# A change to a kernel

A Trainium2 kernel in Tile for eight cores. Each change is traced through the code before it is run; then its result is given, and at the end why.

## The inputs

From the reference program:

~~~python
kernel_name = 'mk_prb_d1_jaxref_r4_e43d69'
_drawn_inputs = setup_float32
def setup_float32(seed: int=0):
    np.random.seed(seed)
    _w = jnp.asarray
    def _L0_attn_setup():
        import jax, jax.numpy as jnp
        import numpy as np
        import math
        D_MODEL = 256
        NUM_HEADS = 16
        D_HEAD = D_MODEL // NUM_HEADS
        N_FREQ = D_HEAD // 2 + 1
        COMPRESSION_RATIO = 0.5
        def _spectral_filter(t, mask):
            tf = jnp.fft.rfft(t, axis=-1)
            tf = tf * mask
            return jnp.fft.irfft(tf, n=t.shape[-1], axis=-1).astype(t.dtype)
        key = jax.random.key(0)
        k_x, k_qkv, k_out, k_b, k_m = jax.random.split(key, 5)
        B, S = (2, 512)
        x = jax.random.normal(k_x, (B, S, D_MODEL), dtype=jnp.float32)
        w_qkv = jax.random.normal(k_qkv, (D_MODEL, 3 * D_MODEL), dtype=jnp.float32) / math.sqrt(D_MODEL)
        w_out = jax.random.normal(k_out, (D_MODEL, D_MODEL), dtype=jnp.float32) / math.sqrt(D_MODEL)
        b_out = jax.random.normal(k_b, (D_MODEL,), dtype=jnp.float32) * 0.01
        init_logit = math.log(COMPRESSION_RATIO / (1.0 - COMPRESSION_RATIO))
        mask_logits = init_logit + 0.1 * jax.random.normal(k_m, (N_FREQ,), dtype=jnp.float32)
        return {'x': x, 'w_qkv': w_qkv, 'w_out': w_out, 'b_out': b_out, 'mask_logits': mask_logits}
    _L0_attn_in = _L0_attn_setup()
    def _L0_ffn_setup():
        import jax, jax.numpy as jnp
        import numpy as np
        import math
        BETA = 0.9
        THRESHOLD = 1.0
        NUM_STEPS = 5
        ALPHA = 2.0
        @jax.custom_vjp
        def spike_fn(u):
            return (u > 0).astype(u.dtype)
        def _spike_fwd(u):
            return (spike_fn(u), u)
        def _spike_bwd(u, g):
            s = jnp.pi / 2.0 * ALPHA * u
            return (g * (ALPHA / 2.0) / (1.0 + s * s),)
        spike_fn.defvjp(_spike_fwd, _spike_bwd)
        key = jax.random.key(0)
        k1, k2, k3 = jax.random.split(key, 3)
        n_embd = 256
        x = jax.random.normal(k1, (4, 512, n_embd), dtype=jnp.float32)
        W_fc = jax.random.normal(k2, (4 * n_embd, n_embd), dtype=jnp.float32) / math.sqrt(n_embd)
        W_proj = jax.random.normal(k3, (n_embd, 4 * n_embd), dtype=jnp.float32) / math.sqrt(4 * n_embd)
        return {'x': x, 'W_fc': W_fc, 'W_proj': W_proj}
    _L0_ffn_in = _L0_ffn_setup()
    _d = {'L0_attn_x': _L0_attn_in['x'], 'L0_attn_w_qkv': _L0_attn_in['w_qkv'], 'L0_attn_w_out': _L0_attn_in['w_out'], 'L0_attn_b_out': _L0_attn_in['b_out'], 'L0_attn_mask_logits': _L0_attn_in['mask_logits'], 'L0_ffn_W_fc': _L0_ffn_in['W_fc'], 'L0_ffn_W_proj': _L0_ffn_in['W_proj']}
    _x0 = _d['L0_attn_x']
    _d['L0_attn_x'] = jax.random.normal(jax.random.fold_in(jax.random.key(0), 1), (2, 2048, 256), dtype=_x0.dtype)
    del _x0
    return _d
def setup_float32(seed=0):
    import zlib
    import numpy as np
    out = dict(_drawn_inputs(seed))
    spreads = {}
    factors = {'L0_attn_b_out': 7.009, 'L0_attn_mask_logits': 35.705}
    for name, (base, spread) in spreads.items():
        noise = np.random.default_rng([zlib.crc32(name.encode()), seed]).standard_normal(out[name].shape)
        drawn = base * np.exp(spread * noise) if base else spread * noise
        out[name] = jnp.asarray(drawn.astype(out[name].dtype))
    for name, factor in factors.items():
        out[name] = (out[name] * factor).astype(out[name].dtype)
    return out
def setup_inputs():
    return {k: jnp.asarray(v).astype(jnp.bfloat16) for k, v in setup_float32(0).items()}
~~~

## The kernel

This version passes the check below.

~~~python
import math
from contextlib import ExitStack
import ml_dtypes
import numpy as np
import concourse.bass as bass
import concourse.tile as tile
from concourse import mybir
from concourse.kernels.custom_comms.operand import DstId, remote_transfer
from concourse.libnrt import (
    PhysicalAddress,
    get_dma_mask_from_physical,
    logical_to_physical_core_id,
)
BF = mybir.dt.bfloat16
F32 = mybir.dt.float32
I16 = mybir.dt.int16
ALU = mybir.AluOpType
ACTF = mybir.ActivationFunctionType
ET = mybir.EngineType
P = 128
SC = 128.0 / math.log(2.0)
BIAS3 = math.log(3.0) + 0.0011
ONES2 = float(np.array([0x3F803F80], np.uint32).view(np.float32)[0])
GROUPS = [list(range(8))]
SAFE = 60.0
def input_shard_spec():
    return {"L0_attn_x": ("core_a", ("core_b", "hbm"), None)}
def _consts():
    k = np.arange(P)
    ident = np.eye(P, dtype=np.float32)
    sel = np.zeros((P, P), np.float32)
    for m in range(P):
        sel[(m // 32) * 32 + 16 + m % 16, m] = 1.0
    blk = (k[:, None] // 16 == k[None, :] // 16)
    even = ((k // 16) % 2 == 0)[None, :]
    heads = (k[:, None] // 16 == np.arange(32)[None, :] % 8)
    cbf = np.concatenate([ident, sel, blk & even, blk & ~even, heads], 1).astype(np.float32)
    f = np.arange(9)[:, None]
    ang = 2 * np.pi * f * (k % 16)[None, :] / 16
    w = np.full((9, 1), 2.0)
    w[0] = w[8] = 1.0
    gw = w / 64.0 * SC
    cs = np.concatenate([np.cos(ang), np.sin(ang), np.cos(ang) * gw, np.sin(ang) * gw], 1).astype(np.float32)
    return cbf, cs
def _spike_count(y):
    f = np.float32
    m, c = f(0), 0
    for _ in range(5):
        m = f(f(f(0.9) * m) + y) - (f(1) if m - f(1) > 0 else f(0))
        c += m - f(1) > 0
    return c
def _spike_thresholds():
    out = []
    for j in range(1, 6):
        lo, hi = np.float32(0), np.float32(4)
        while np.nextafter(lo, hi) < hi:
            mid = np.float32((np.float64(lo) + np.float64(hi)) / 2)
            if mid == lo or mid == hi:
                break
            lo, hi = (mid, hi) if _spike_count(mid) < j else (lo, mid)
        out.append(float(lo))
    return out
def _phys(arm, logical):
    return logical_to_physical_core_id(logical, arm.node_id_4, trn_type="TRN2")
def _pick(ps, pd, n, taken):
    free = get_dma_mask_from_physical(ps, pd) & ~taken
    got = [e for e in range(16) if free >> e & 1][:n]
    assert len(got) == n
    return sum(1 << e for e in got)
def kernel(tc, ins, outs):
    nc = tc.nc
    out = outs[0]
    x = ins["L0_attn_x"]
    cbf_np, cs_np = _consts()
    with ExitStack() as es:
        cp = es.enter_context(tc.sbuf_pool(name="const", bufs=1))
        sp = es.enter_context(tc.sbuf_pool(name="work", bufs=2))
        pp = es.enter_context(tc.sbuf_pool(name="probs", bufs=24))
        ps = es.enter_context(tc.psum_pool(name="ps", bufs=1))
        pv = es.enter_context(tc.psum_pool(name="pv", bufs=2))
        es.enter_context(tc.manual_schedule(engines={ET.PE, ET.Activation, ET.DVE, ET.SP, ET.Pool}))
        def A1():
            return pv.tile([P, 512], F32, name="acc")
        def S():
            return sbank[int(next(sorder))]
        def SB():
            return S()[:].bitcast(BF)
        sbank = [ps.tile([P, 2, 512], F32, name="s" + str(k)) for k in range(3)]
        sorder = iter("012" + "01201201201201021021201201210210212012012102102012012021012012102102102120120120120101202100210210210210212012012120120120120120120120210210210212")
        def evac(dst, src, eng="D"):
            if eng == "A":
                nc.scalar.copy(dst, src)
            else:
                nc.vector.tensor_copy(dst, src)
        x_sb = cp.tile([P, 4, 256], BF, name="x_sb")
        xv = x[0].rearrange("(p t) d -> p t d", p=P)
        ml = cp.tile([9, 1], BF, name="ml")
        wqkv = cp.tile([P, 2, 768], BF, name="wqkv")
        cbf = cp.tile([P, 544], BF, name="cbf")
        cs = cp.tile([9, 512], F32, name="cs")
        wfc = cp.tile([P, 8, 256], BF, name="wfc")
        wpr = cp.tile([P, 2, 1024], BF, name="wpr")
        b_sb = cp.tile([P, 256], BF, name="b_sb")
        wo = cp.tile([P, 4, 256], BF, name="wo")
        wqv = ins["L0_attn_w_qkv"].rearrange("(k p) n -> p k n", p=P)
        nc.sync.dma_start(out=x_sb[:, 0:2], in_=xv[:, 0:2])
        nc.scalar.dma_start(out=ml[:], in_=ins["L0_attn_mask_logits"].rearrange("(p o) -> p o", o=1))
        nc.scalar.preload_act_table_set("natural_log_exp_and_others")
        nc.sync.dma_start(out=cbf[:], in_=nc.inline_tensor(cbf_np.astype(ml_dtypes.bfloat16), name="c_bf")[:])
        nc.sync.dma_start(out=wqkv[:, :, 0:256], in_=wqv[:, :, 0:256])
        nc.sync.dma_start(out=cs[:], in_=nc.inline_tensor(cs_np, name="c_cs")[:])
        nc.sync.dma_start(out=wqkv[:, :, 256:768], in_=wqv[:, :, 256:768])
        nc.sync.dma_start(out=x_sb[:, 2:4], in_=xv[:, 2:4])
        nc.sync.dma_start(out=wfc[:], in_=ins["L0_ffn_W_fc"].rearrange("(f p) d -> p f d", p=P))
        nc.sync.dma_start(out=wpr[:], in_=ins["L0_ffn_W_proj"].rearrange("(k p) f -> p k f", p=P))
        nc.sync.dma_start(out=b_sb[:], in_=ins["L0_attn_b_out"].rearrange("(o d) -> o d", o=1).broadcast_to([P, 256]))
        ident = cbf[:, 0:P]
        sel = cbf[:, P : 2 * P]
        heads = cbf[:, 4 * P : 4 * P + 32]
        warm = cp.tile([P, 512], BF, name="warm")
        nc.vector.memset(warm[:], 0.0)
        warm_ps = S()
        def warmup(n):
            for _ in range(n):
                nc.tensor.matmul(warm_ps[:, 0, :], lhsT=warm[:, 0:P], rhs=warm[:], start=True, stop=True)
        warmup(8)
        every = cp.tile([P, 8, 4, 256], BF, name="every")
        vaug = cp.tile([P, 4, 4, 16, 32], BF, name="vaug")
        def vaug_ones(s):
            nc.gpsimd.memset(vaug[:, s].rearrange("p t h i -> p (t h i)").bitcast(F32)
                             .rearrange("p (a i) -> p a i", i=16)[:, :, 8:16], ONES2)
        vaug_ones(0)
        kvo = cp.tile([P, 2048], BF, name="kvo")
        kvr = cp.tile([P, 3, 2048], BF, name="kvr")
        peaks = cp.tile([P, 8, 2], F32, name="peaks")
        cc = es.enter_context(tc.collective(replica_groups=GROUPS, shared_outs=[kvr[:], every[:], peaks[:]], sems=7))
        st = cp.tile([P, 4, 6], F32, name="st")
        mv = cp.tile([P, 4, 2], F32, name="mv")
        lnv = cp.tile([P, 4], F32, name="lnv")
        rstd = cp.tile([P, 4], F32, name="rstd")
        xn = cp.tile([P, 4, 256], BF, name="xn")
        xnT = cp.tile([P, 2, 512], BF, name="xnT")
        def stats(h):
            for t in (2 * h, 2 * h + 1):
                nc.vector.bn_stats(st[:, t, :], x_sb[:, t, :])
            for t in (2 * h, 2 * h + 1):
                nc.vector.bn_aggr(mv[:, t, :], st[:, t, :])
        eps = cp.tile([P, 1], F32, name="eps")
        nc.vector.memset(eps[:], 1e-5)
        def rs(h):
            sl = slice(2 * h, 2 * h + 2)
            nc.scalar.activation(lnv[:, sl], mv[:, sl, 1], ACTF.Ln, bias=eps[:, 0:1])
            nc.scalar.activation(rstd[:, sl], lnv[:, sl], ACTF.Exp, scale=-0.5)
        def norm(h):
            for t in (2 * h, 2 * h + 1):
                nc.vector.tensor_scalar(xn[:, t, :], x_sb[:, t, :], mv[:, t, 0:1], rstd[:, t : t + 1], ALU.subtract, ALU.mult)
        nl = cp.tile([9, 1], F32, name="nl")
        m2 = cp.tile([9, 1], F32, name="m2")
        acs = cp.tile([9, 2 * P], F32, name="acs")
        bd = cp.tile([P, 2, P], BF, name="bd")
        wqT = cp.tile([P, 4, P], BF, name="wqT")
        wq2 = cp.tile([P, 2, 512], BF, name="wq2")
        stats(0)
        nc.vector.tensor_scalar(nl[:], ml[:], -1.0, 44.0, ALU.mult, ALU.min)
        nc.scalar.activation(m2[:], nl[:], ACTF.Exp)
        nc.scalar.activation(m2[:], m2[:], ACTF.Ln, bias=1.0)
        nc.scalar.activation(m2[:], m2[:], ACTF.Exp, scale=-2.0)
        nc.vector.tensor_scalar(acs[:], cs[:, 2 * P : 4 * P], m2[:, 0:1], None, ALU.mult)
        rs(0)
        norm(0)
        wqT_ps = pv.tile([P, 1024], BF, name="acc")
        for hf in range(2):
            for kd in range(2):
                nc.tensor.transpose(wqT_ps[:, (hf * 2 + kd) * P : (hf * 2 + kd + 1) * P],
                                    wqkv[:, kd, hf * P : (hf + 1) * P], ident)
        nc.scalar.copy(wqT[:].rearrange("p a b -> p (a b)"), wqT_ps[:, 0:512])
        warmup(1)
        bd_ps = S()
        for j in range(2):
            nc.tensor.matmul(bd_ps[:, 0, 0:P], lhsT=acs[:, j * P : (j + 1) * P], rhs=cs[:, j * P : (j + 1) * P],
                             start=j == 0, stop=j == 1)
        for par in range(2):
            nc.vector.tensor_tensor(bd[:, par, :], bd_ps[:, 0, 0:P], cbf[:, (2 + par) * P : (3 + par) * P], ALU.mult)
        stats(1)
        def wq2_half(hf):
            w_ps = A1()
            for kd in range(2):
                nc.tensor.matmul(w_ps[:, kd * 256 : (kd + 1) * 256], lhsT=wqT[:, hf * 2 + kd, :],
                                 rhs=bd[:].rearrange("p a b -> p (a b)"), start=True, stop=True)
            evac(wq2[:, :, hf * 256 : (hf + 1) * 256], w_ps[:].rearrange("p (k n) -> p k n", k=2), "A" if hf == 0 else "D")
        def xT(h):
            x_ps = pv.tile([P, 1024], BF, name="acc")
            for kd in range(2):
                for t in range(2):
                    nc.tensor.transpose(x_ps[:, kd * 256 + t * P : kd * 256 + (t + 1) * P],
                                        xn[:, 2 * h + t, kd * P : (kd + 1) * P], ident)
            evac(xnT[:, :, h * 256 : (h + 1) * 256], x_ps[:, 0:512].rearrange("p (k n) -> p k n", k=2), "A" if h == 0 else "D")
        def kv(s, lo, hi):
            return kvo[:, lo:hi] if s == 0 else kvr[:, s - 1, lo:hi]
        qT = cp.tile([P, 4, 512], BF, name="qT")
        def kproj(hf, lo, n):
            k_ps = A1()[:] if lo or hf else S()[:, 0, :]
            for kd in range(2):
                nc.tensor.matmul(k_ps[:, 0:n], lhsT=wqkv[:, kd, 256 + hf * P : 256 + (hf + 1) * P],
                                 rhs=xnT[:, kd, lo : lo + n], start=kd == 0, stop=kd == 1)
            evac(kvo[:, hf * 512 + lo : hf * 512 + lo + n], k_ps[:, 0:n])
        def qproj(qds, h, eng="D"):
            q_ps = (A1()[:] if h == 0 else S()[:, 0, :]).rearrange("p (a b) -> p a b", b=256)
            n = len(qds)
            for i, qd in enumerate(qds):
                for kd in range(2):
                    nc.tensor.matmul(q_ps[:, i, :], lhsT=wq2[:, kd, qd * P : (qd + 1) * P],
                                     rhs=xnT[:, kd, h * 256 : (h + 1) * 256], start=kd == 0, stop=kd == 1)
            evac(qT[:, qds[0] : qds[0] + n, h * 256 : (h + 1) * 256], q_ps[:, 0:n, :], eng)
        def vproj(h):
            v_ps = A1()
            for t in range(2):
                for kd in range(2):
                    nc.tensor.matmul(v_ps[:, t * 256 : (t + 1) * 256],
                                     lhsT=xnT[:, kd, (2 * h + t) * P : (2 * h + t + 1) * P], rhs=wqkv[:, kd, 512:768],
                                     start=kd == 0, stop=kd == 1)
            evac(kvo[:, 1024 + h * 512 : 1536 + h * 512], v_ps[:])
        def vaug_fill(s):
            nc.gpsimd.tensor_copy(
                vaug[:, s, :, :, 0:16],
                kv(s, 1024, 2048).rearrange("p (t h i) -> p t h i", t=4, h=16))
        QS = ((0, 256), (256, 128), (384, 128))
        KT = (2, 4, 4)
        probs = {}
        dve_units = [4, 6, 9, 12, 15, 18, 19, 21, 24, 26, 28, 31, 34, 35, 37, 39, 41, 43, 45, 47, 48, 51, 53, 55, 58, 60, 62]
        pool_products = [12, 18, 19, 21, 24, 26, 28, 34, 35, 37, 39, 41, 53, 55, 58]
        def scores(u, i):
            h, qd, s, tp = u
            hf = qd // 2
            q0, qn = QS[h]
            rest = None
            for a in range(2):
                sc = S()
                for k in range(KT[h]):
                    t = KT[h] * tp + k
                    for b in range(2):
                        g = 2 * a + b
                        nc.tensor.matmul(sc[:, b, k * qn : (k + 1) * qn],
                                         lhsT=kv(s, hf * 512 + t * P, hf * 512 + (t + 1) * P)[32 * g : 32 * g + 32],
                                         rhs=qT[32 * g : 32 * g + 32, qd, q0 : q0 + qn],
                                         start=True, stop=True, tile_position=(32 * g, 0))
                if a == 0 and i in dve_units:
                    tt = pp.tile([P, 2, 512], BF, name="T", bufs=3)
                    ee = pp.tile([P, 2, 512], BF, name="E", bufs=6)
                    mm = pp.tile([P, 2, 512], BF, name="M", bufs=6)
                    nc.vector.tensor_scalar(tt[:].bitcast(I16), sc[:], 16384.0, 0.0, ALU.add, ALU.max)
                    probs[u, a] = [ee, mm]
                    rest = (tt, ee, mm)
                else:
                    pt = pp.tile([P, 2, 512], BF, name="pt", bufs=14)
                    nc.scalar.activation(pt[:], sc[:], ACTF.Exp, bias=BIAS3, scale=1.0 / SC)
                    probs[u, a] = [pt]
            def split():
                if rest is not None:
                    tt, ee, mm = rest
                    nc.vector.tensor_scalar(mm[:].bitcast(I16), tt[:].bitcast(I16), 0x7F, 0x3F00, ALU.bitwise_and, ALU.bitwise_or)
                    nc.vector.tensor_scalar(ee[:].bitcast(I16), tt[:].bitcast(I16), 0x7F80, None, ALU.bitwise_and)
                    (nc.gpsimd if i in pool_products else nc.vector).tensor_tensor(mm[:], tt[:], mm[:], ALU.mult)
            return split
        acc = {}
        idle = {5: 0, 6: 0, 7: 1, 8: 0, 9: 0, 10: 0, 11: 1, 13: 0, 14: 0, 15: 4, 16: 1, 17: 0, 18: 1, 20: 0, 22: 3, 23: 0, 24: 1, 25: 0, 26: 0, 27: 1, 28: 0, 29: 0, 30: 1, 31: 1, 32: 1, 33: 1, 34: 3, 35: 0, 36: 1, 37: 0, 38: 1, 39: 0, 40: 1, 41: 1, 43: 1, 44: 1, 45: 0, 46: 1, 47: 0, 48: 0, 49: 0, 50: 4, 51: 1, 52: 0, 53: 0, 55: 1, 56: 1, 57: 0, 58: 0, 59: 0, 60: 0, 61: 0, 62: 4, 63: 0}
        def akey(u):
            h, qd = u[0], u[1]
            return (h, qd // 2)
        npv = {}
        def pvmm(u, i):
            h, qd, s, tp = u
            key = akey(u)
            qn = QS[h][1]
            if key not in acc:
                acc[key] = pv.tile([P, 2, qn], F32, name="acc")
            npv.setdefault(key, 0)
            first, last = npv[key] == 0, npv[key] == (15 if h == 0 else 7)
            ops = []
            for k in range(KT[h]):
                for n in range(2):
                    for g in range(4):
                        lst = probs[u, g // 2]
                        if n < len(lst):
                            ops.append((g, KT[h] * tp + k, lst[n][:, g % 2, k * qn : (k + 1) * qn]))
            seen = [0] * 4
            total = [sum(1 for o in ops if o[0] == g) for g in range(4)]
            for g, t, rhs in ops:
                hd = (qd // 2) * 8 + 2 * g + qd % 2
                nc.tensor.matmul(acc[key][32 * g : 32 * g + 32, qd % 2, :], lhsT=vaug[:, s, t, hd, :], rhs=rhs,
                                 start=first and seen[g] == 0, stop=last and seen[g] == total[g] - 1,
                                 tile_position=(0, 32 * g))
                seen[g] += 1
            if not last:
                for _ in range(idle.get(i, 2) - (max(total) > KT[h])):
                    for m in range(256 // qn):
                        for g in range(4):
                            nc.tensor.matmul(acc[key][32 * g : 32 * g + 32, qd % 2, :], lhsT=warm[:, 0:32],
                                             rhs=warm[:, 0:qn], start=False, stop=False, tile_position=(0, 32 * g))
            npv[key] += 1
        onorm = cp.tile([P, 4, 512], BF, name="onorm")
        later = {}
        def finish(key, i):
            final = i is None
            h, hf = key
            q0, qn = QS[h]
            o = sp.tile([P, 2, qn], BF, name="o")
            r = sp.tile([P, 2, qn], F32, name="r")
            evac(o[:], acc[key][:])
            def inverse():
                d_ps = S()
                nc.tensor.matmul(d_ps[:, 0, 0 : 2 * qn], lhsT=sel, rhs=o[:].rearrange("p a b -> p (a b)"), start=True, stop=True)
                nc.scalar.activation(r[:].rearrange("p a b -> p (a b)"), d_ps[:, 0, 0 : 2 * qn], ACTF.Ln)
                nc.scalar.activation(r[:], r[:], ACTF.Exp, scale=-1.0)
                eng = nc.vector if final else nc.gpsimd
                eng.tensor_tensor(onorm[:, 2 * hf : 2 * hf + 2, q0 : q0 + qn], o[:], r[:], ALU.mult)
            if final:
                inverse()
            else:
                later.setdefault(i + 3, []).append(inverse)
        base = cp.tile([P, 4, 256], F32, name="base")
        wfcT = cp.tile([P, 2, 1024], BF, name="wfcT")
        wprT = cp.tile([P, 8, 256], BF, name="wprT")
        hT = cp.tile([P, 8, 512], BF, name="hT")
        def f_wfc(kd):
            tp = SB()
            for f in range(8):
                nc.tensor.transpose(tp[:, 0, f * P : (f + 1) * P], wfc[:, f, kd * P : (kd + 1) * P], ident)
            evac(wfcT[:, kd, :], tp[:, 0, :])
        def f_wpr(kd):
            tp = SB()
            for f in range(8):
                nc.tensor.transpose(tp[:, 0, f * P : (f + 1) * P], wpr[:, kd, f * P : (f + 1) * P], ident)
            evac(wprT[:, :, kd * P : (kd + 1) * P], tp[:, 0, :].rearrange("p (f b) -> p f b", f=8))
        def f_h(h, p, eng, bank):
            hp = A1()[:] if bank == "A" else S()[:, 0, :]
            sl = slice(256 * h, 256 * h + 256)
            for b in range(2):
                f = 2 * p + b
                for kd in range(2):
                    nc.tensor.matmul(hp[:, b * 256 : (b + 1) * 256], lhsT=wfcT[:, kd, f * P : (f + 1) * P], rhs=xnT[:, kd, sl],
                                     start=kd == 0, stop=kd == 1)
            hr = sp.tile([P, 2, 256], F32, name="hr")
            nc.vector.tensor_scalar(hr[:], hp.rearrange("p (a b) -> p a b", a=2), 0.0, None, ALU.max)
            (nc.vector if eng == "D" else nc.gpsimd).tensor_tensor(hT[:, 2 * p : 2 * p + 2, sl], hr[:], hr[:], ALU.mult)
        y = cp.tile([P, 4, 256], F32, name="y")
        def f_y(h, p, bank):
            yp = A1()[:] if bank == "A" else S()[:, 0, :]
            t, d = 2 * h + p // 2, slice((p % 2) * P, (p % 2) * P + P)
            for f in range(8):
                nc.tensor.matmul(yp[:, 0:P], lhsT=hT[:, f, t * P : (t + 1) * P], rhs=wprT[:, f, d], start=f == 0, stop=f == 7)
            evac(y[:, t, d], yp[:, 0:P])
        xb = cp.tile([P, 4, 256], F32, name="xb")
        cnt = cp.tile([P, 4, 256], F32, name="cnt")
        spk = cp.tile([P, 4, 256], F32, name="spk")
        def f_xb():
            for t in range(4):
                nc.gpsimd.tensor_tensor(xb[:, t, :], x_sb[:, t, :], b_sb[:], ALU.add)
        def scan_ops(h, eng):
            def F(tl):
                return tl[:, 2 * h : 2 * h + 2, :].rearrange("p a b -> p (a b)")
            c, k, yh = F(cnt), F(spk), F(y)
            theta = _spike_thresholds()
            ops = [lambda: (nc.vector if eng == "D" else nc.gpsimd).tensor_scalar(c, yh, theta[0], None, ALU.is_gt)]
            for th in theta[1:]:
                if eng == "D":
                    ops.append(lambda th=th: nc.vector.scalar_tensor_tensor(c, yh, th, c, ALU.is_gt, ALU.add))
                else:
                    ops.append(lambda th=th: nc.gpsimd.tensor_scalar(k, yh, th, None, ALU.is_gt))
                    ops.append(lambda: nc.gpsimd.tensor_tensor(c, c, k, ALU.add))
            return ops
        def scan_end(h):
            sl = slice(2 * h, 2 * h + 2)
            nc.vector.scalar_tensor_tensor(base[:, sl, :], cnt[:, sl, :], 0.2, xb[:, sl, :], ALU.mult, ALU.add)
        def late_loads():
            wov = ins["L0_attn_w_out"].rearrange("(hf j par i) d -> j i hf par d", hf=2, j=4, par=2, i=16)
            for j in range(4):
                for hf in range(2):
                    nc.sync.dma_start(out=wo[32 * j : 32 * j + 16, 2 * hf : 2 * hf + 2, :], in_=wov[j, :, hf])
        mine = cp.tile([P, 4, 256], BF, name="mine")
        opt = {}
        def tiles(h):
            return range(QS[h][0] // P, (QS[h][0] + QS[h][1]) // P)
        def oproj(h, qds):
            if h not in opt:
                opt[h] = A1()[:] if h < 2 else S()[:, 0, :]
            for n, t in enumerate(tiles(h)):
                for qd in qds:
                    nc.tensor.matmul(opt[h][:, n * 256 : (n + 1) * 256], lhsT=onorm[:, qd, t * P : (t + 1) * P],
                                     rhs=wo[:, qd, :], start=qd == 0 and n == 0, stop=qd == 3 and n == len(tiles(h)) - 1)
        def omine(h):
            sl = slice(tiles(h)[0], tiles(h)[-1] + 1)
            nc.vector.tensor_tensor(mine[:, sl, :].rearrange("p a b -> p (a b)"), opt[h][:, 0 : 2 * QS[h][1]],
                                    base[:, sl, :].rearrange("p a b -> p (a b)"), ALU.add)
        ov = out.rearrange("b (c p t) d -> (b c) p t d", c=4, p=P)
        def send():
            pieces = (slice(0, 2), slice(2, 3), slice(3, 4))
            for arm in tc.SwitchCoreId([ET.Pool], n=512):
                me = arm.logical
                r0 = me - me % 8
                for j, sl in enumerate(pieces):
                    if me % 8 == 0:
                        cc.wait_inc(cc.sems[3 + j], 8 * 7, acquire=[every[:, 1:8, sl]])
                    else:
                        pa = PhysicalAddress.from_phys(_phys(arm, r0))
                        m = _pick(arm.pa.phys, pa.phys, 8, 0)
                        cc.remote_dma_fused([remote_transfer(
                            dst_ids=[DstId(rid=pa.rid, pnc=pa.pnc)], dma_engine_mask=m,
                            remote_sem=cc.sems[3 + j].sem, src=mine[:, sl], dst=every[:, me % 8, sl])])
            for arm in tc.SwitchCoreId([ET.SP], n=512):
                if arm.logical % 8 == 0:
                    for sl in pieces:
                        nc.sync.dma_start(out=ov[0, :, sl], in_=mine[:, sl])
                        nc.sync.dma_start(out=ov[1:8, :, sl].rearrange("r p t d -> p r t d"), in_=every[:, 1:8, sl])
        ksq = wpr[:, 0, :]
        qsq = wfc[:].rearrange("p (a c) b -> p a (c b)", a=4)
        peak = cp.tile([P, 2], F32, name="peak")
        top = cp.tile([P, 2], F32, name="top")
        topb = cp.tile([P, 2], BF, name="topb")
        top1 = cp.tile([1, 2], F32, name="top1")
        flag = cp.tile([1, 1], mybir.dt.int32, name="flag")
        def square_k():
            nc.gpsimd.tensor_tensor(ksq, kvo[:, 0:1024], kvo[:, 0:1024], ALU.mult)
        def square_q(h):
            sl = slice(256 * h, 256 * h + 256)
            nc.gpsimd.tensor_tensor(qsq[:, :, sl], qT[:, :, sl], qT[:, :, sl], ALU.mult)
        def norms_k():
            n_ps = A1()
            for g in range(4):
                nc.tensor.matmul(n_ps[32 * g : 32 * g + 32, 0:256], lhsT=heads, rhs=ksq[:, 256 * g : 256 * g + 256],
                                 start=True, stop=True, tile_position=(0, 32 * g))
            nc.vector.tensor_reduce(peak[:, 0:1], n_ps[:, 0:256], mybir.AxisListType.X, ALU.max)
        def norms_q():
            n_ps = A1()
            for g in range(4):
                nc.tensor.matmul(n_ps[32 * g : 32 * g + 32, :], lhsT=heads, rhs=qsq[:, g, :],
                                 start=True, stop=True, tile_position=(0, 32 * g))
            nc.vector.tensor_reduce(peak[:, 1:2], n_ps[:], mybir.AxisListType.X, ALU.max)
        def share_peaks():
            n = cc.remote_dma_broadcast_einops(peaks[:], peak[:], remote_sem=cc.sems[6], repeat="R p f -> S p R f")
            cc.wait_inc(cc.sems[6], n, acquire=[peaks[:]])
        def top_peaks():
            nc.vector.tensor_reduce(top[:], peaks[:].rearrange("p r f -> p f r"), mybir.AxisListType.X, ALU.max)
            nc.vector.tensor_copy(topb[:], top[:])
        def fold_peaks():
            t_ps = A1()
            for n in range(2):
                nc.tensor.matmul(t_ps[0:1, n * P : (n + 1) * P], lhsT=topb[:, n : n + 1], rhs=ident, start=True, stop=True)
            nc.vector.tensor_reduce(top1[:], t_ps[0:1, 0 : 2 * P].rearrange("p (f r) -> p f r", f=2), mybir.AxisListType.X, ALU.max)
        def decide():
            nc.vector.tensor_scalar(flag[:], top1[:, 0:1], top1[:, 1:2], (SAFE * SC) ** 2, ALU.mult, ALU.is_le)
        def exact_attention():
            sc, one = [sbank[0], sbank[2]], A1()
            oneb = one[:].bitcast(BF)
            with tc.sbuf_pool(name="exact", bufs=1) as xp:
                for hf, par in ((0, 0), (0, 1), (1, 0), (1, 1)):
                  with tc.For_i(0, 4) as t:
                      oq = xp.tile([P, 4, 32], BF, name="oq")
                      nc.vector.memset(oq[:], 0.0)
                      qs = xp.tile([P, P], BF, name="qs")
                      nc.vector.tensor_copy(qs[:], qT[:, 2 * hf + par, bass.ds(t * P, P)])
                      for g in range(4):
                          rows = slice(32 * g, 32 * g + 32)
                          for s in range(4):
                              nc.tensor.matmul(sc[s // 2][:, s % 2, :], lhsT=qs[rows, :], rhs=kv(s, hf * 512, hf * 512 + 512)[rows], start=True, stop=True, tile_position=(32 * g, 0))
                          mx = xp.tile([P, 4], F32, name="mx")
                          for n in range(2):
                              nc.vector.tensor_reduce(mx[:, n : n + 1], sc[n][:].rearrange("p a b -> p (a b)"), mybir.AxisListType.X, ALU.max)
                          nc.vector.tensor_tensor(mx[:, 2:3], mx[:, 0:1], mx[:, 1:2], ALU.max)
                          nc.vector.tensor_scalar(mx[:, 3:4], mx[:, 2:3], -1.0 / SC, None, ALU.mult)
                          pr = wfc[:].rearrange("p (a b) c -> p a (b c)", a=2)
                          for n in range(2):
                              nc.scalar.activation(pr[:, n, :], sc[n][:].rearrange("p a b -> p (a b)"), ACTF.Exp, bias=mx[:, 3:4], scale=1.0 / SC)
                          pT = wpr[:].rearrange("p a (b c) -> p a b c", b=8)
                          for n in range(2):
                              for j in range(8):
                                  nc.tensor.transpose(oneb[:, j * P : (j + 1) * P], pr[:, n, j * P : (j + 1) * P], ident)
                              nc.vector.tensor_copy(pT[:, n], oneb.rearrange("p (a b) -> p a b", a=8))
                          for k in range(16):
                              nc.tensor.matmul(one[:, 0:32], lhsT=pT[:, k // 8, k % 8, :], rhs=vaug[:, k // 4, k % 4, hf * 8 + 2 * g + par, :], start=k == 0, stop=k == 15)
                          rd = xp.tile([P, 1], F32, name="rd")
                          nc.vector.reciprocal(rd[:], one[:, 16:17])
                          nc.vector.tensor_scalar(oq[:, g, 0:16], one[:, 0:16], rd[:, 0:1], None, ALU.mult)
                      nc.tensor.transpose(oneb[:, 0:P], oq[:].rearrange("p g i -> p (g i)"), ident)
                      nc.vector.tensor_copy(onorm[:, 2 * hf + par, bass.ds(t * P, P)], oneb[:, 0:P])
            for h in range(2):
                for t in range(2):
                    for qd in range(4):
                        nc.tensor.matmul(sc[h][:, 0, t * 256 : (t + 1) * 256], lhsT=onorm[:, qd, (2 * h + t) * P : (2 * h + t + 1) * P],
                                         rhs=wo[:, qd, :], start=qd == 0 and t == 0, stop=qd == 3 and t == 1)
                nc.vector.tensor_tensor(mine[:, 2 * h : 2 * h + 2, :].rearrange("p a b -> p (a b)"), sc[h][:, 0, :],
                                        base[:, 2 * h : 2 * h + 2, :].rearrange("p a b -> p (a b)"), ALU.add)
        def exchange():
            for arm in tc.SwitchCoreId([ET.Pool], n=512):
                me = arm.logical
                for d in range(1, 4):
                    peer = me - me % 4 + (me % 4 + d) % 4
                    pa = PhysicalAddress.from_phys(_phys(arm, peer))
                    m = _pick(arm.pa.phys, pa.phys, 16, 0)
                    cc.remote_dma_fused([remote_transfer(
                        dst_ids=[DstId(rid=pa.rid, pnc=pa.pnc)], dma_engine_mask=m,
                        remote_sem=cc.sems[d - 1].sem, src=kvo[:], dst=kvr[:, d - 1])])
            vaug_fill(0)
            for s in range(1, 4):
                vaug_ones(s)
            nc.gpsimd.memset(wo[:].rearrange("p a b -> p (a b)").bitcast(F32), 0.0)
            late_loads()
            for s in range(1, 4):
                cc.wait_inc(cc.sems[s - 1], 16, acquire=[kvr[:, s - 1]])
                vaug_fill(s)
            f_xb()
        units = [(0, 2 * hf + par, 0, tp) for hf in range(2) for tp in range(2) for par in range(2)]
        units += [(0, qd, s, tp) for qd in range(4) for s in range(1, 4) for tp in range(2)]
        units += [(c, qd, s, 0) for c in (1, 2) for qd in range(4) for s in range(4)]
        fill = {
            0: [lambda: xT(1), lambda: vproj(0), lambda: kproj(0, 256, 256)],
            1: [lambda: vproj(1), lambda: kproj(1, 0, 512), lambda: exchange()],
            2: [lambda: wq2_half(1), lambda: qproj([2, 3], 0, "D")],
        }
        def add(i, fn):
            fill.setdefault(i, []).append(fn)
        add(56, lambda: scan_end(0))
        for fn in (lambda: oproj(0, range(4)), lambda: omine(0)):
            add(57, fn)
        add(60, lambda: scan_end(1))
        for fn in (lambda: oproj(1, range(4)), lambda: omine(1)):
            add(61, fn)
        add(63, lambda: oproj(2, (0, 1)))
        add(30, square_k)
        for i, fn in zip([5, 7, 23, 25], (lambda: f_wfc(0), lambda: f_wfc(1), lambda: f_wpr(0), lambda: f_wpr(1))):
            add(i, fn)
        for h, hu, he, hm, yu, ym in ((0, [10, 16, 22, 29], "DGGD", "SSSS", [32, 37, 38, 45], "AASA"),
                                      (1, [26, 28, 39, 44], "GGGG", "AAAA", [47, 49, 52, 53], "AAAA")):
            for p in range(4):
                add(hu[p], lambda h=h, p=p, he=he, hm=hm: f_h(h, p, he[p], hm[p]))
                add(yu[p], lambda h=h, p=p, ym=ym: f_y(h, p, ym[p]))
        for n, i in enumerate([6, 13]):
            add(i, lambda n=n: qproj([2 * n, 2 * n + 1], 1))
        for n, i in enumerate([23, 31]):
            add(i, lambda n=n: square_q(n))
        for i, fn in zip([33, 41], (norms_k, lambda: (norms_q(), share_peaks()))):
            add(i, fn)
        for i, fn in zip([51, 55, 58], (top_peaks, fold_peaks, decide)):
            add(i, fn)
        for h, eng, u0, step in ((0, "G", 47, 0.95), (1, "D", 54, 0.65)):
            for n, fn in enumerate(scan_ops(h, eng)):
                add(u0 + int(n * step + 1e-6), fn)
        xT(0)
        warmup(1)
        wq2_half(0)
        warmup(1)
        kproj(0, 0, 256)
        rs(1)
        norm(1)
        warmup(1)
        qproj([0], 0, "A")
        qproj([1], 0, "D")
        warmup(1)
        LAG = 3
        order = {4: 1, 5: 2, 7: 1, 8: 1, 9: 1, 10: 1, 11: 2, 12: 2, 14: 2, 15: 2, 16: 1, 17: 2, 19: 2, 20: 2, 21: 2, 22: 1, 24: 2, 25: 1, 27: 2, 28: 2, 29: 1, 30: 1, 31: 2, 33: 2, 36: 2, 37: 1, 39: 1, 40: 1, 42: 2, 44: 1, 46: 1, 47: 2, 49: 1, 50: 2, 55: 2, 59: 1, 60: 2, 62: 2}
        pend = []
        def drain_one(i):
            e = pend.pop(0)
            pvmm(e, i)
            key = akey(e)
            if npv[key] == (16 if key[0] == 0 else 8):
                finish(key, i)
        for i, u in enumerate(units):
            split = scores(u, i)
            pend.append(u)
            mode = order.get(i, 0)
            if mode:
                split()
            if mode == 2:
                while len(pend) > LAG and i >= 3:
                    drain_one(i)
            for fn in fill.get(i, []) + later.get(i, []):
                fn()
            if not mode:
                split()
            while len(pend) > LAG and i >= 3:
                drain_one(i)
        safe = nc.values_load(flag[0:1, 0:1], engines=[ET.PE, ET.Activation, ET.DVE, ET.Pool, ET.SP], min_val=0, max_val=1)
        while len(pend) > 1:
            drain_one(i)
        with tc.If(safe > 0, preferred_fallthrough_block=True) as fast:
            drain_one(None)
            oproj(2, (2, 3))
            omine(2)
            send()
        with fast.Else():
            exact_attention()
            send()
~~~

## The check

Each version is built for the chip and then run in the instruction-level simulator with its race detector on. The run must end, and the outputs must be finite and agree with the reference within bounds. A version can fail by a data race, a semaphore race, a deadlock, NaN or inf, wrong values, a read of memory that it has not written, or a refusal by the build. The simulator fills memory that was never written with NaN and refuses most reads of bytes that still belong to an earlier tile. Tile gives a tile its slot at its first write; tiles of one tag take their slots in the order in which the code first writes them, while other ready work may be reordered; a deadlock over slots is found when the kernel is built.

## Change 1, to the kernel above

~~~diff
--- before.py
+++ after.py
@@ -86,7 +86,7 @@
         def SB():
             return S()[:].bitcast(BF)
         sbank = [ps.tile([P, 2, 512], F32, name="s" + str(k)) for k in range(3)]
-        sorder = iter("012" + "01201201201201021021201201210210212012012102102012012021012012102102102120120120120101202100210210210210212012012120120120120120120120210210210212")
+        sorder = iter("012" + "012012012012010210212012012102102120120121021020120120210120121021021020120120120121021201020120120120121021020210210210210201201212010210120")
         def evac(dst, src, eng="D"):
             if eng == "A":
                 nc.scalar.copy(dst, src)
@@ -174,7 +174,6 @@
                 nc.tensor.transpose(wqT_ps[:, (hf * 2 + kd) * P : (hf * 2 + kd + 1) * P],
                                     wqkv[:, kd, hf * P : (hf + 1) * P], ident)
         nc.scalar.copy(wqT[:].rearrange("p a b -> p (a b)"), wqT_ps[:, 0:512])
-        warmup(1)
         bd_ps = S()
         for j in range(2):
             nc.tensor.matmul(bd_ps[:, 0, 0:P], lhsT=acs[:, j * P : (j + 1) * P], rhs=cs[:, j * P : (j + 1) * P],
@@ -300,6 +299,8 @@
             npv[key] += 1
         onorm = cp.tile([P, 4, 512], BF, name="onorm")
         later = {}
+        den = cp.tile([P, 2, 256], BF, name="den")
+        nc.gpsimd.memset(den[:].rearrange("p a b -> p (a b)").bitcast(F32), ONES2)
         def finish(key, i):
             final = i is None
             h, hf = key
@@ -312,12 +313,15 @@
                 nc.tensor.matmul(d_ps[:, 0, 0 : 2 * qn], lhsT=sel, rhs=o[:].rearrange("p a b -> p (a b)"), start=True, stop=True)
                 nc.scalar.activation(r[:].rearrange("p a b -> p (a b)"), d_ps[:, 0, 0 : 2 * qn], ACTF.Ln)
                 nc.scalar.activation(r[:], r[:], ACTF.Exp, scale=-1.0)
-                eng = nc.vector if final else nc.gpsimd
-                eng.tensor_tensor(onorm[:, 2 * hf : 2 * hf + 2, q0 : q0 + qn], o[:], r[:], ALU.mult)
+                nc.vector.tensor_tensor(onorm[:, 2 * hf : 2 * hf + 2, q0 : q0 + qn], o[:], r[:], ALU.mult)
+            def quotient():
+                nc.gpsimd.tensor_tensor(onorm[:, 2 * hf : 2 * hf + 2, q0 : q0 + qn], o[:], den[:, :, 0:qn], ALU.divide)
             if final:
                 inverse()
             else:
-                later.setdefault(i + 3, []).append(inverse)
+                for g in range(4):
+                    nc.sync.dma_start(out=den[32 * g : 32 * g + 16, :, 0:qn], in_=o[32 * g + 16 : 32 * g + 32])
+                later.setdefault(i + 3, []).append(quotient)
         base = cp.tile([P, 4, 256], F32, name="base")
         wfcT = cp.tile([P, 2, 1024], BF, name="wfcT")
         wprT = cp.tile([P, 8, 256], BF, name="wprT")
@@ -450,7 +454,7 @@
         def decide():
             nc.vector.tensor_scalar(flag[:], top1[:, 0:1], top1[:, 1:2], (SAFE * SC) ** 2, ALU.mult, ALU.is_le)
         def exact_attention():
-            sc, one = [sbank[0], sbank[2]], A1()
+            sc, one = [sbank[0], sbank[1]], A1()
             oneb = one[:].bitcast(BF)
             with tc.sbuf_pool(name="exact", bufs=1) as xp:
                 for hf, par in ((0, 0), (0, 1), (1, 0), (1, 1)):
~~~

### Trace

1. Hunks in order.
 - `sorder`: a new bank string for the three two-bank PSUM tiles `sbank`.
 - One `warmup(1)` before `bd_ps` is removed (PE writes to `sbank[0]`).
 - `den`, [128, 2, 256] bf16 in the `const` pool, is added with a Pool memset.
 - `inverse` is always on VectorE; a new `quotient` on Pool uses `ALU.divide`.
 - Non-final `finish` issues four SP DMAs from `o` to `den` and queues `quotient` at `i + 3`.
 - `exact_attention` takes `sbank[0], sbank[1]` instead of `sbank[0], sbank[2]`.

2. Does `next(sorder)` run dry? The S() calls are: `warm_ps`, `bd_ps` and `kproj(0, 0, 256)`, 3; 64 units of `scores` twice, 128; `qproj(..., 1)`, 2; `f_wfc` and `f_wpr`, 4; `f_h` with "SSSS", 4; `f_y` with "AASA", 1; `oproj(2)`, 1; denominators, 6 in the old version. The old total is 149. The new one has only the final `inverse`, so 144. Counted in tens, the old long string holds 149 characters (152 with "012") and the new one 144 (147 with "012"). Both leave three unused, and both the calls and the characters fell by five. `iter` need not be exhausted, so there is no StopIteration.

3. Can a new bank choice overwrite a live value? `scores`, `f_h`, `f_y`, `qproj` and the transposes each read their bank in the statements right after the matmuls, before another S() call in program order. Tile orders the next PE write after that read. The one long-lived holder is `opt[2]`, opened by `oproj(2, (0, 1))` at unit 63 and read by `omine(2)` in the fast branch. Between them stands the final `inverse` with its `d_ps = S()`. These are calls 143 and 144, long-string positions 140 and 141. The tail from position 131 is "0121201021" then "0120", which gives bank pair 1 for `opt[2]` and 0 for `d_ps`. They differ, so the partial sum survives.

4. The slow branch now writes `sbank[1]`, which by this count holds the half-built `opt[2]`. Does it destroy something needed? `exact_attention` rebuilds every row of `mine` from `sc[h]`, and `opt[2]` is read only in the other branch. Each first matmul there has `start=True`, which by the Trainium skill's PSUM page clears the bits of the bank and overwrites. `one` is from `pv`, another pool. Neither `sc` entry aliases the other.

5. Removed `warmup(1)`: its target is scratch that no one reads, and `warmup(8)` remains. `bd_ps` is on bank 1. No wait that a consumer needs goes with it.

6. `den` initial contents: the memset covers `p (a b)` = 512 bf16 = 256 fp32 words on all 128 partitions, with the bit pattern of two bf16 ones. So rows 32g+16 to 32g+31, which no DMA writes, hold 1.0 when `quotient` reads all 128 rows. No unwritten bytes are read.

7. Is the denominator in the right rows? `vaug` columns 16:32 are ones, so accumulator rows 32g+16+j hold the sum for the head in rows 32g. The old `sel` maps output m to row (m // 32) * 32 + 16 + m % 16, so row 32g+j gets row 32g+16+j. The DMA `den[32 * g : 32 * g + 16, :, 0:qn]` from `o[32 * g + 16 : 32 * g + 32]` makes the same map, [16, 2, qn] on each side; qn is 256 then 128. The `qd % 2` plane is kept.

8. Rows 32g+16.. of `onorm` used to be about 1 and are now the raw sums over 1.0. Do they reach the output? `oproj` contracts over all 128 rows with `wo`, which is memset to 0.0; `late_loads` fills only rows 32j to 32j+15. A finite sum times zero adds nothing. On the safe branch scores are bounded by `SAFE = 60`, so 2048 terms of about 3·e^60 stay far within bf16 range. The useful rows divide by a positive sum.

9. `den` has a single buffer, where `o` and `r` have two. Can a second `finish` overwrite it before the first `quotient` is written in the program? Unit e is drained at iteration e+3. Key (0, 0) ends with unit 19, so at i = 22; (0, 1) with unit 31, at 34; (1, 0) with 39, at 42; (1, 1) with 47, at 50; (2, 0) with 55, at 58. The quotients fall at 25, 37, 45, 53 and 61. Each precedes the next DMA group by at least five units. All five are below 64, so none is dropped from `later`. Key (2, 1) is finished with None and goes through `inverse`.

10. Consumers of the quotients in `onorm`: `oproj(0)` at 57 follows 25 and 37; `oproj(1)` at 61 follows 45 and 53; `oproj(2, (0, 1))` at 63 follows 61. All reads come after the writes in program order.

11. Ordering of the new accesses. SP reads `o` after the DVE evacuation; Pool reads `den` after four DMAs. By the DMA page a semaphore's full count is needed, as the queue alone does not order DMAs; Tile emits those waits from the tracked tiles. The next DMA group waits on the preceding Pool read. Could SP and Pool block each other? SP at 34 waits for Pool's quotient at 25; Pool at 37 waits for SP's DMAs at 34. Every wait points backward in program order. SP's earlier `late_loads` waits for the Pool memset of `wo` at unit 1. No cycle forms.

12. Unused `r` in the non-final case is never written, so by first-write allocation it takes no slot and the final `r` gets one. `o` has two slots and lives three units or so.

13. Operand legality: `o`, `den` and `onorm` are all SBUF bf16, starting at partition 0, so Pool may touch them. The Trainium skill does not say whether Pool's `tensor_tensor` takes divide; nothing printed forbids it. The DMAs are plain HWDGE copies, no cast. Precision: `o` was already rounded to bf16 before the old matmul with `sel`, and Ln/Exp is replaced by a division.

14. Space: growth is 1 KiB per partition; the const, work and probs tiles sum to about 196,000 bytes against roughly 212,900 usable. It fits.

15. Weighing: no failure was found. The riskiest new access is the single `den` rewritten by SP while Pool divides by it; `later.setdefault(i + 3, []).append(quotient)` with finishes eight or more units apart closes it. What remains is whether the builder accepts the Pool divide. The forecast is a pass.

Verdict before the run: it passes the check (chance of passing: 83 in 100).

### Result

The version was refused by the build.

~~~text
AssertionError: tensor_tensor on nc.gpsimd: divide with in0 dt.bfloat16, in1 dt.bfloat16 and out dt.bfloat16 has no Pool-engine datapath: with a floating-point out the Pool engine runs only pow, or add, subtract and mult on floating-point inputs (neuron-cc: NCC_IBIR766 "the Pool engine only supports pow/add/subtract/mult for float TensorTensor", or NCC_IXCG966 / NCC_IXCG083 when in0 is a 32- or 64-bit integer); use nc.vector.tensor_tensor
~~~

## Trying a fix

The message names a `tensor_tensor` on `nc.gpsimd` with `divide`, both inputs and the output bf16. Only the new line in `quotient` matches: `o`, `den` and `onorm` are all BF tiles, and its op is `ALU.divide`. For a floating-point output the message allows Pool only pow, or add, subtract and mult on float inputs. The old line ran on Pool because it multiplied `o` by the inverse in `r`; the change turned that product into a quotient and kept the engine. Step 13 left this point open. The other printed Pool `tensor_tensor` calls multiply or add, so none repeats the slip. A repair needs an engine that divides. The message names `nc.vector`, which keeps the DMA-fed denominator and needs neither a reciprocal tile nor another bf16 rounding.

~~~diff
--- before.py
+++ after.py
@@ -316,5 +316,5 @@
                 nc.vector.tensor_tensor(onorm[:, 2 * hf : 2 * hf + 2, q0 : q0 + qn], o[:], r[:], ALU.mult)
             def quotient():
-                nc.gpsimd.tensor_tensor(onorm[:, 2 * hf : 2 * hf + 2, q0 : q0 + qn], o[:], den[:, :, 0:qn], ALU.divide)
+                nc.vector.tensor_tensor(onorm[:, 2 * hf : 2 * hf + 2, q0 : q0 + qn], o[:], den[:, :, 0:qn], ALU.divide)
             if final:
                 inverse()
~~~

VectorE takes the refused division on the same SBUF operands, all starting at partition 0. Tile still makes it wait for the four DMAs, and makes the next DMAs into `den` wait for it; quotients at 25, 37, 45, 53 and 61 precede their `oproj` readers. No tile or bank is added. `S()` is called 144 times and 3 + 141 characters serve it. A fault behind the build's first refusal remains possible, but none was found. Chance of passing: 87 in 100.

The patched version stopped with an error in the simulator.

~~~text
concourse.bass_interp.WorkerFailure: Worker process crashed during simulation: 1 (exit code 1), 2 (exit code 1), 3 (exit code 1), 4 (exit code 1), 5 (exit code 1), 6 (exit code 1), 7 (exit code 1), 8 (exit code 1)
Worker 1 raised NotImplementedError: DVE TensorTensor wait:S[DMAHW2_88]>=48 out=[dt.bfloat16@onorm_195_set:[[2048, 128], [512, 2], [1, 256]]] in=[dt.bfloat16@o_2444_set:[[512, 128], [1, 512]], dt.bfloat16@den_196_set:[[512, 128], [1, 512]]] op=AluOpType.divide  update:S[DVE_88]++1 layer=timed_kernel: divide has no VectorE implementation on trn2 (neuron-cc rejects it); use GpSimd
(The other workers' errors are in this exception's `raised`, and on stderr.)
~~~

### A second try, on top of the first

The first try's patch fell short. The build's refusal is gone, but VectorE cannot run that operation either: the message says `divide` has no VectorE implementation on trn2. Worker 1 raised it for the patched line in `quotient`, with `onorm`, `o` and `den` as operands. The other workers also crashed; their errors are not printed. The new message's "use GpSimd" cannot be followed with these dtypes, since the build refused the float divide on Pool. So neither of these engines takes `ALU.divide` here, and the operation itself is the fault. A repair has to supply the quotient as a reciprocal and a product. `exact_attention` already calls `nc.vector.reciprocal`, and the kernel before the change multiplied bf16 `o` by F32 `r` on Pool. The tile `r` is still declared in `finish`, and no other printed line divides.

~~~diff
--- before.py
+++ after.py
@@ -316,5 +316,6 @@
                 nc.vector.tensor_tensor(onorm[:, 2 * hf : 2 * hf + 2, q0 : q0 + qn], o[:], r[:], ALU.mult)
             def quotient():
-                nc.vector.tensor_tensor(onorm[:, 2 * hf : 2 * hf + 2, q0 : q0 + qn], o[:], den[:, :, 0:qn], ALU.divide)
+                nc.vector.reciprocal(r[:], den[:, :, 0:qn])
+                nc.gpsimd.tensor_tensor(onorm[:, 2 * hf : 2 * hf + 2, q0 : q0 + qn], o[:], r[:], ALU.mult)
             if final:
                 inverse()
~~~

Both operations have printed precedents, and `r` in F32 adds no bf16 rounding. The memset ones and the positive sums give finite reciprocals. `r` has two slots, as before the change, and is first written at 25, 37, 45, 53, 61 and then in the final `inverse`, the order of its `tile()` calls. DVE waits for the DMAs, Pool for DVE, all backward in program order. A later fault that the crash hid is the main risk. Chance of passing: 89 in 100.

The patched version passed the check.

The run confirms that the patched version builds and agrees with the reference in the simulator; it was not run on a chip. The patch cures the fault for the check, since no divide is left. The first try's "A repair needs an engine that divides" is false: a reciprocal and a product serve. The denominators of all but the last `finish` stay off TensorE and ScalarE; the final `inverse` still uses both. Given up is the one-instruction quotient on Pool alone, as VectorE now forms each reciprocal. `exact_attention` runs only when the flag is 0, so the pass does not prove its hunk.

## Why change 1 failed

The rule that decides the case comes from the build's message: a Pool `tensor_tensor` with a floating-point output has no divide. The refusal comes while the kernel is being built; the code calls the first `quotient()` at unit 25.

The kernel before the change was protected by its operation: its Pool line in `inverse` used `ALU.mult` on `o` and the reciprocal in `r`, which ScalarE formed through Ln and Exp.

The first try's run gave a second rule: a VectorE `tensor_tensor` with divide has no implementation on trn2, although the build's message had pointed to that engine.

On a chip. The build refuses this version, so no program exists and nothing reaches a chip.

The trace in hindsight. Step 13 let the fault through. It wrote "nothing printed forbids it" and took the absence of a rule for permission, although it had named the gap. The printed code gave a signal: every other Pool `tensor_tensor` in it uses `ALU.mult` or `ALU.add`, so `ALU.divide` was a new pair of operation and engine. Step 15 named the gap again but ranked `den` above it, and its forecast of a pass was false.

The first try changed the engine and kept the operation, on the word of the message's last clause. No printed line divided on VectorE either, whereas `exact_attention` already showed a reciprocal followed by a product.

Other counts of the trace were false. In step 2 the new long string holds 141 characters, 144 with "012", so the 144 calls use it up exactly; no three are left over. The old long string holds 146, 149 with "012", and its 149 calls use it up exactly too. In step 3 the new string ends in "12010210120", so calls 143 and 144 take banks 2 and 0: `opt[2]` sits in `sbank[2]`, not `sbank[1]`. Step 4 therefore had it backwards: the hunk `[sbank[0], sbank[1]]` keeps `exact_attention` off the bank of `opt[2]`. The conclusions of steps 2 to 4 still hold, that no call runs dry and no needed value is overwritten.

To carry over. When a change gives a `tensor_tensor` a new ALU operation, check that operation with its engine and its input and output dtypes. By the messages, a `tensor_tensor` on Pool with a floating-point output allows only pow, or add, subtract and mult on floating-point inputs, and VectorE has no divide there on trn2; a reciprocal and a product passed the check.
